# A change to a kernel

A Trainium2 kernel in raw Bass. Each change is traced through the code before it is run; then its result is given, and at the end why.

## The inputs

The reference program's inputs, by name, type and shape:

~~~text
x: float32 [4, 512, 256]
ctx_1024: float32 [4, 1601, 256]
L0_attn_Wq: float32 [256, 1024]
L0_attn_Wk: float32 [256, 1024]
L0_attn_Wv: float32 [256, 1024]
L0_attn_Wo: float32 [1024, 256]
L0_attn_bo: float32 [256]
L0_attn_rel_pos_bias: float32 [16, 256]
L0_xattn_Wq: float32 [256, 256]
L0_xattn_bq: float32 [256]
L0_xattn_Wkv: float32 [512, 256]
L0_xattn_bkv: float32 [512]
L0_xattn_q_gamma: float32 [16]
L0_xattn_k_gamma: float32 [16]
L0_ffn_classifier_weight: float32 [40, 256]
L0_ffn_e_score_correction_bias: float32 [40]
L0_ffn_gate_up_proj: float32 [40, 256, 256]
L0_ffn_down_proj: float32 [32, 256, 128]
~~~

## The kernel

This version passes the check below. Parts that the changes do not touch are left out, as marked.

~~~python
import math
from collections import namedtuple
from contextlib import ExitStack
import concourse.bass as bass
from concourse import mybir
F32 = mybir.dt.float32
F32R = mybir.dt.float32r
I32 = mybir.dt.int32
ALU = mybir.AluOpType
ACT = mybir.ActivationFunctionType
AX = mybir.AxisListType
P = 128
B, T, D = 4, 512, 256
KD = D // P
TT = T // P
H = 16
# ... lines 17 to 22 left out
XD = D // H
E_ROUTED, E_ALL, TOP_K, INTER = 32, 40, 6, 128
ROUTE_SCALE = 2.5
TILES = B * TT
LN_EPS = 1e-5
RMS_EPS = 1.1920928955078125e-07
RSQRT_MAGIC = 0x5F3759DF
REGION = B * T
N_TILES = TILES * TOP_K + E_ROUTED
IDLE = 1 + E_ROUTED * REGION
TRASH = IDLE + P
# ... lines 34 to 40 stand in the diff
    def then_wait(self, ins):
        self.n += 1
        ins.then_inc(self.sem, 1)
        self.eng.wait_ge(self.sem, self.n)
def rsqrt(dve, chain, out, x, tmp, done=None):
    chain.then_wait(dve.tensor_scalar(out.bitcast(I32), x.bitcast(I32), -0.5, float(RSQRT_MAGIC),
                                      ALU.mult, ALU.add))
    for step in range(3):
        chain.then_wait(dve.scalar_tensor_tensor(out=tmp, in0=out, scalar=-0.5, in1=out,
                                                 op0=ALU.mult, op1=ALU.mult))
        chain.then_wait(dve.tensor_tensor(tmp, tmp, x, ALU.mult))
        last = dve.scalar_tensor_tensor(out=out, in0=tmp, scalar=1.5, in1=out,
                                        op0=ALU.add, op1=ALU.mult)
        if step == 2 and done is not None:
            last.then_inc(done, 1)
        else:
            chain.then_wait(last)
def layernorm(dve, chain, out, x, tiles, stats, mean_var, var, rstd, tmp, done=None):
    for t in range(tiles):
        last = dve.bn_stats(stats[:, t, :], x[:, t, :])
    chain.then_wait(last)
    for t in range(tiles):
        last = dve.bn_aggr(mean_var[:, t, :], stats[:, t, :])
    chain.then_wait(last)
    chain.then_wait(dve.tensor_scalar(var, mean_var[:, 0:tiles, 1], LN_EPS, None, ALU.add))
    rsqrt(dve, chain, rstd, var, tmp)
    for t in range(tiles):
        last = dve.tensor_scalar(out[:, t, :], x[:, t, :], mean_var[:, t, 0:1], rstd[:, t:t + 1],
                                 ALU.subtract, ALU.mult)
        if done is not None and t % TT == TT - 1:
            last.then_inc(done, 1)
    return last
def self_attention(nc, held, x, wq, wk, wv, wo, bo, bias_rev, ext_scratch, x1, rows, parts):
    STEPS = PAIRS * TT
    LAG_T = 2
    LAG_PV = 4
    SLOTS = 6
# ... lines 78 to 81 left out
    LOAD_X_AT = 15
# ... lines 83 to 88 left out
    LAST = STEPS * B + LOAD_X_AT + 1
# ... lines 90 to 110 left out
    with ExitStack() as ctx:
        def sb(name, shape, dt=F32):
            return ctx.enter_context(nc.sbuf_tensor("sa_" + name, shape, dt))
        def bank(name):
            return ctx.enter_context(nc.psum_tensor("sa_" + name, [P, 512], F32))
        def sem(name):
            return held.enter_context(nc.semaphore("sa_" + name))
        ident = sb("ident", [P, P])
# ... lines 119 to 123 left out
        x_sb = sb("x", [P, TT, D])
# ... lines 125 to 135 left out
        stats = sb("stats", [P, TT, 6])
        mean_var = sb("mean_var", [P, TT, 2])
        var = sb("var", [P, TT])
        rstd = sb("rstd", [P, TT])
        tmp = sb("tmp", [P, TT])
# ... lines 141 to 162 left out
        xn_ready = sem("xn_ready")
# ... lines 164 to 180 left out
        filled = sem("filled")
# ... lines 182 to 184 left out
        def wait_out(eng, f):
            if act_out[f]:
                eng.wait_ge(fill_out_act, act_out[f])
            if dve_out[f]:
                eng.wait_ge(fill_out, dve_out[f])
# ... lines 190 to 531 left out
def cross_attention(nc, held, finished, psum_left, x1, ctx_t, wq_t, bq, wkv_t, bkv, q_gamma, k_gamma, x2, cls_t, score_bias, rows,
# ... lines 533 to 535 left out
    QUADS = H // 4
    KT = -(-M_KEYS // P)
    GROUPS = [(0, 4), (4, 8), (8, 12), (12, KT)]
    KB_OF = [0, 1, 0, 2]
    SLOTS = QUADS * KT
    LAG_PV = 2
# ... lines 542 to 545 left out
    SPAN_AT = [0, 400, 800, M_KEYS - SPAN]
# ... lines 547 to 565 left out
    LOAD_X_AT = 15
    STORE_AT = 6
    NORM_X_AT = 44
    O_AT = 4
    PRO_BANKS = [6, 7, 0, 1, 2, 3, 4, 5]
# ... lines 571 to 577 stand in the diff
    ROUTE_LOAD_AT = {(B - 2, 30): 0, (B - 2, 32): 1, (B - 1, 16): 2}
    ROUTE_NORM_AT = {(B - 2, 38): 0, (B - 1, 1): 1, (B - 1, 17): 2}
# ... lines 580 to 585 left out
    HUGE = 3.0e38
# ... lines 587 to 604 left out
    act_out, dve_out, prepared, before = {}, {}, {}, {}
    n_act = n_dve = 0
    for b in range(-1, B + 1):
        for s in slots_of(b):
            group = (b * SLOTS + s - LAG_PV) // KT
# ... lines 610 to 627 left out
    with ExitStack() as ctx:
        def sb(name, shape, dt=F32):
            return ctx.enter_context(nc.sbuf_tensor("xa_" + name, shape, dt))
        def sem(name):
            return held.enter_context(nc.semaphore("xa_" + name))
# ... lines 633 to 635 left out
        x_sb = sb("x", [P, TT, D])
# ... lines 637 to 647 left out
        ident = sb("ident", [P, P])
        ones = sb("ones", [P, P], F32R)
        stats = sb("stats", [P, TT, 6])
        mean_var = sb("mean_var", [P, TT, 2])
        var = sb("var", [P, TT])
        rstd = sb("rstd", [P, TT])
        tmp = sb("tmp", [P, TT])
# ... lines 655 to 671 left out
        o_norm = sb("o_norm", [P, TT, 4, XD])
# ... lines 673 to 680 left out
        packed = packed_area.rearrange("p (t w) -> p t w", w=ROW)
        meta = packed[:, :, D:].rearrange("p t (a k) -> p t a k", k=TOP_K)
# ... lines 683 to 691 left out
        picks, weights, choice = by_expert(raw[0][:], 0), by_expert(raw[0][:], 160), with_sentinels(raw[0][:], 320)
        place, left = by_expert(raw[1][:], 0), with_sentinels(raw[1][:], 160)
        ones_r, earlier_r, mask = piece(ct_hi[0][:], 0, P), piece(ct_hi[0][:], P, P), by_expert(ct_hi[0][:], 2 * P)
        counted = [piece(ct_hi[1][:], i * 200, 200) for i in range(2)]
        at = ROUTED * TT * ROW
        cls = piece(k_area[:], at, KD * E_ALL).rearrange("p (c e) -> p c e", c=KD)
        bias_row = piece(k_area[:], at + 80, E_ALL)
# ... lines 699 to 705 left out
        zero_w = sb("zero_w", [P, TT])
        banks = ctx.enter_context(nc.psum_tensor("xa_banks", [P, 8, 512], F32))
# ... lines 708 to 713 left out
        const_ready = sem("const_ready")
# ... lines 715 to 719 left out
        xn_ready = sem("xn_ready")
# ... lines 721 to 744 left out
        x2_part = sem("x2_part")
# ... lines 746 to 748 left out
        router_in = sem("router_in")
# ... lines 750 to 754 left out
        mask_ready = sem("mask_ready")
        row_ready = sem("row_ready")
# ... lines 757 to 762 left out
        def wait_out(eng, f):
            if act_out[f]:
                eng.wait_ge(prep_out_act, act_out[f])
            if dve_out[f]:
                eng.wait_ge(prep_out, dve_out[f])
# ... lines 768 to 828 left out
        def run_gpsimd(pool, more_consts):
# ... lines 830 to 898 left out
            def send(n):
# ... lines 900 to 902 left out
                pool.indirect_dma_start(
                    out=rows, out_offset=bass.IndirectOffsetOnAxis(ap=place_i[:, t, k:k + 1], axis=0),
                    in_=packed[:, t, :], in_offset=None).then_inc(sent[0], 16)
            pool.wait_ge(wkv_in, 16)
            chain.then_wait(pool.memset(ident[:], 0.0))
            chain.then_wait(pool.memset(xt[:, 0, 0:P], 0.0))
            pool.affine_select(out=ident[:], in_=ident[:], compare_op=ALU.not_equal, fill=1.0,
                               base=0, pattern=[[-1, P]], channel_multiplier=1
                               ).then_inc(const_ready, 1)
            pool.wait_ge(const_ready, 1)
            for j in range(4):
                chain.then_wait(pool.memset(xt[ROWS * j:ROWS * j + 1, 0, 0:P], 1.0))
            pool.tensor_copy(ones[:], xt[:, 0, 0:P]).then_inc(const_ready, 1)
            finished(pool)
            for v in v_one:
                last = pool.memset(v[:, :, :, XD:XD + 1], 1.0)
            last.then_inc(const_ready, 1)
            sends = 0
            for b in range(-1, B + 1):
                nb = b + 1
                for s in slots_of(b):
# ... lines 924 to 929 stand in the diff
                        cols = x_sb[:, :, (g % QUADS) * 4 * XD:(g % QUADS + 1) * 4 * XD]
                        pool.tensor_tensor(cols, cols, o_norm[:].rearrange("p t j d -> p t (j d)"),
                                           ALU.add).then_inc(x2_part, 1)
                    if 0 <= b < B and s == STORE_AT:
                        pool.wait_ge(x_in, 16 * (b + 1))
                        pool.tensor_tensor(x_sb[:], x_sb[:],
# ... lines 936 to 1263 left out
        def run_vector(dve):
# ... lines 1265 to 1368 left out
            def evacuate(b, s):
# ... lines 1370 to 1419 left out
                else:
                    group = (b * SLOTS + s) // KT - 1
                    heads = banks[:, bank, :].rearrange("p (t j d) -> p t j d", t=TT, j=4)
                    chain.then_wait(dve.reciprocal(rec[:], heads[:, :, :, XD:XD + 1]
                                                   .rearrange("p t j d -> p t (j d)")))
                    if group >= 1:
                        dve.wait_ge(x2_part, group)
# ... lines 1427 to 1432 stand in the diff
                          ).then_inc(xn_ready, 1)
            def shift(b):
                for n in range(2 * H * TT):
                    h, t, half = n // (2 * TT), n // 2 % TT, n % 2
                    dve.wait_ge(max_psum, 2 * H * TT * b + n + 1)
                    dve.tensor_reduce(maxima[:, h, t, half:half + 1],
                                      banks[:, 2 * (n % 2):2 * (n % 2) + 2, 0:SPAN],
                                      AX.XY, ALU.max).then_inc(max_ready, 1)
# ... lines 1441 to 1476 left out
            for b in range(-1, B + 1):
# ... lines 1478 to 1483 left out
                for s in slots_of(b):
# ... lines 1485 to 1488 left out
                    if j >= 0 and j % KT == KT - 1:
                        group = j // KT
# ... lines 1491 to 1511 left out
                    if s == GAIN_Q_AT:
                        dve.tensor_tensor(q_heads, q_heads, gain[:].unsqueeze(1)
                                          .to_broadcast([P, TT * H, XD]), ALU.mult
                                          ).then_inc(q_ready, 1)
                    if s == NORM_X_AT and nb + 1 < B:
                        normalise_x(nb + 1)
        def through(eng):
# ... lines 1519 to 1532 stand in the diff
    H_RING = 3
    W_RING = 3
    Y_RING = 16
    SCATTERS = 8
    SUM_LOADS = 8
    EARLY = 40
# ... lines 1539 to 1545 stand in the diff
    with ExitStack() as ctx:
        def sb(name, shape, dt=F32):
            return ctx.enter_context(nc.sbuf_tensor("mo_" + name, shape, dt))
        def skip(name, n=None):
            sb("skip_" + name, [P, (SKIPS[name] if n is None else n) // 4])
        def sem(name):
            return held.enter_context(nc.semaphore("mo_" + name))
        scores = sb("scores", [P, TT, E_ALL])
        ident = sb("ident", [P, P])
        ones = sb("ones", [P, P])
        ones_r = sb("ones_r", [P, P], F32R)
        earlier = sb("earlier", [P, P])
        earlier_r = sb("earlier_r", [P, P], F32R)
        numbers = sb("numbers", [P, E_ROUTED * TILES], I32)
        region_at = sb("region_at", [P, E_ALL])
        trash_at = sb("trash_at", [P, TT, TOP_K])
        spare_no = sb("spare_no", [P, TT, TOP_K])
        tile_no = sb("tile_no", [P, 1])
        spare_at = sb("spare_at", [P, N_TILES])
        skip("end_consts", 2560)
        skip("x")
        packed = sb("packed", [P, TT, ROW])
        xt = sb("xt", [P, KD, T])
        same = sb("same", [P, TT, TOP_K, E_ALL])
        choice = sb("choice", [P, TT, E_ALL + SENTINELS])
# ... lines 1571 to 1577 stand in the diff
        place_i = sb("place_i", [P, TT, TOP_K], I32)
        zero_w = sb("zero_w", [P, TT])
        stats = sb("stats", [P, TT, 6])
        mean_var = sb("mean_var", [P, TT, 2])
# ... lines 1582 to 1598 stand in the diff
        steer = sb("steer", [1, 2 * N_TILES], I32)
        skip("end_router", 5056)
        skip("to_send")
        xs = sb("xs", [P, X_RING, ROW])
        own = sb("own", [P, N_TILES, 2])
        dest = sb("dest", [P, N_TILES], I32)
        skip("end_rows", 64)
        w_all = sb("w_all", [P, E_ROUTED * (KD * 2 * INTER + D)])
        DOWN_AT = E_ROUTED * KD * 2 * INTER
        acc = sb("acc", [P, TT * LAST, D])
        xs_t = [sb(f"xs_t{i}", [P, KD, P]) for i in range(T_RING)]
        silu = [sb(f"silu{i}", [P, P]) for i in range(2)]
        gu = [sb(f"gu{i}", [P, KD * 2 * INTER]) for i in range(W_RING)]
        hidden_t = [sb(f"hidden_t{i}", [P, P]) for i in range(H_RING)]
        y = [sb(f"y{i}", [P, D]) for i in range(Y_RING)]
# ... lines 1614 to 1633 stand in the diff
        diag_ready = sem("diag_ready")
        diag_psum = sem("diag_psum")
        steer_ready = sem("steer_ready")
# ... lines 1637 to 1643 left out
        y_psum = sem("y_psum")
        own_ready = sem("own_ready")
# ... lines 1646 to 1652 stand in the diff
        meta = packed[:, :, D:].rearrange("p t (a k) -> p t a k", k=TOP_K)
        def tokens(t):
            return own_x[:, t - TT * LAST, :] if t >= TT * LAST else acc[:, t, :]
        def load_weights(sp, lo, hi):
            at, n = lo * KD * 2 * INTER, (hi - lo) * KD * 2 * INTER
            sp.dma_start(w_all[:, at:at + n], gate_up_p[:, at:at + n]).then_inc(w_in, 16)
# ... lines 1659 to 1661 left out
        def parts_landed(eng, t):
            eng.wait_ge(parts_in[t % SUM_LOADS], 16 * (t // SUM_LOADS + 1))
        def tile_landed(eng, t):
            eng.wait_ge(y_sent[t % SCATTERS], 16 * (t // SCATTERS + 1))
        def run_sync(sp):
            kept.through(sp)
            load_weights(sp, FIRST_WEIGHTS, E_ROUTED)
            for i in range(2):
                at = i * E_ROUTED // 2 * D
                sp.dma_start(w_all[:, DOWN_AT + at:DOWN_AT + at + E_ROUTED // 2 * D],
                             down_p[:, at:at + E_ROUTED // 2 * D]).then_inc(w_in, 16)
            kept.stored(sp)
            sp.wait_ge(sent[0], 16 * SENT_BEFORE)
            sp.wait_ge(steer_ready, 1)
# ... lines 1676 to 1682 stand in the diff
                    sp.wait_ge(own_ready, t - X_RING + 1)
                at = sp.value_load(steer[0:1, t:t + 1], min_val=1, max_val=IDLE)
                sp.dma_start(xs[:, t % X_RING, :], rows[bass.ds(at, P), :]).then_inc(xs_in[t % X_RING], 16)
            for i in range(SCATTERS):
                sp.wait_ge(y_sent[i], 16 * (N_TILES // SCATTERS))
            for t in range(TILES):
                at = SPARE + t * P * TOP_K
# ... lines 1690 to 1695 left out
            for b in range(B):
                sp.wait_ge(out_ready, 1 + max(SUM_ORDER.index(t) for t in range(TT * (b + 1))))
                sp.dma_start(out_v[:, TT * b:TT * (b + 1), :],
                             own_x[:] if b == LAST else acc[:, TT * b:TT * (b + 1), :]).then_inc(out_done, 16)
            sp.wait_ge(out_done, 16 * B)
        def more_consts(pool):
# ... lines 1702 to 1710 left out
            chain.then_wait(pool.memset(ident[:], 0.0))
            chain.then_wait(pool.affine_select(out=ident[:], in_=ident[:], compare_op=ALU.not_equal,
                                               fill=1.0, base=0, pattern=[[-1, P]], channel_multiplier=1))
            pool.memset(ones[:], 1.0).then_inc(const_ready, 1)
            pool.wait_ge(const_ready, 1)
            chain.then_wait(pool.tensor_copy(ones_r[:], ones[:]))
            chain.then_wait(pool.affine_select(out=earlier[:], in_=ones[:], compare_op=ALU.is_gt, fill=0.0,
                                               base=0, pattern=[[1, P]], channel_multiplier=-1))
            chain.then_wait(pool.tensor_copy(earlier_r[:], earlier[:]))
            chain.then_wait(pool.memset(region_at[:, E_ROUTED:], FAR))
            numbered(region_at[:, 0:E_ROUTED], [[REGION, E_ROUTED]], 1, 0)
            numbered(trash_at[:], [[P * TOP_K, TT], [P, TOP_K]], TRASH + TT * LAST * TOP_K * P, 1)
# ... lines 1723 to 1729 stand in the diff
            pool.wait_ge(own_ready, t + 1)
            pool.wait_ge(y_ready, t + 1)
            pool.indirect_dma_start(
# ... lines 1733 to 1738 stand in the diff
                pool.indirect_dma_start(
                    out=rows, out_offset=bass.IndirectOffsetOnAxis(ap=place_i[:, t, k:k + 1], axis=0),
                    in_=packed[:, t, :], in_offset=None).then_inc(sent[1], 16)
                if n >= ALONE:
                    send_tile(pool, n - ALONE)
            for t in range(TT * TOP_K - ALONE, N_TILES):
                send_tile(pool, t)
        def run_tensor(pe):
            def keep_busy(n):
# ... lines 1748 to 1760 stand in the diff
                    last = pe.matmul(banks[:, 4, t * E_ALL:(t + 1) * E_ALL], xt[:, c, t * P:(t + 1) * P],
# ... lines 1762 to 1780 stand in the diff
                pe.wait_ge(xs_in[t % X_RING], 16 * (t // X_RING + 1))
                if t >= 2:
                    pe.wait_ge(t_out, t - 1)
                for c in range(KD):
                    last = pe.transpose(banks[:, t % 2, c * P:(c + 1) * P],
                                        xs[:, t % X_RING, c * P:(c + 1) * P], ident[:])
                last.then_inc(t_psum, 1)
            def front(t):
# ... lines 1789 to 1792 left out
                for half in range(2):
                    for c in range(KD):
                        at = c * 2 * INTER + half * INTER
# ... lines 1796 to 1818 left out
            for n, t in enumerate(SUMS_PE):
# ... lines 1820 to 1822 left out
                for k in range(TOP_K):
                    at = (t * TOP_K + k) * D
                    last = pe.matmul(banks[:, n % 2, 0:D], ident[:], w_all[:, at:at + D],
# ... lines 1826 to 1836 stand in the diff
                    act.wait_ge(gu_psum, t - T_RING + 1)
                act.activation(xs_t[t % T_RING][:].rearrange("p c n -> p (c n)"), banks[:, t % 2, 0:KD * P],
                               ACT.Copy).then_inc(t_out, 1)
            def copy_weights(t):
                e = act.value_load(steer[0:1, N_TILES + t:N_TILES + t + 1], min_val=0, max_val=E_ROUTED - 1)
# ... lines 1842 to 1845 left out
            act.wait_ge(steer_ready, 1)
# ... lines 1847 to 1850 left out
            for t in range(N_TILES):
# ... lines 1852 to 1856 left out
                    act.wait_ge(h_ready, t - 1)
# ... lines 1858 to 1883 stand in the diff
            for t in range(TT):
                last = dve.max(top[:, t, :], choice[:, t, :])
            chain.then_wait(last)
# ... lines 1887 to 1952 stand in the diff
                                              .to_broadcast([P, TT, E_ALL]), ALU.add))
            chain.then_wait(dve.tensor_tensor(place[:], place[:], mask[:].bitcast(F32), ALU.mult))
# ... lines 1955 to 1957 left out
            chain.then_wait(dve.tensor_tensor(
                same[:], place[:].unsqueeze(2).to_broadcast([P, TT, TOP_K, E_ALL]),
                six[:, :, 0:TOP_K].unsqueeze(3).to_broadcast([P, TT, TOP_K, E_ALL]), ALU.is_equal))
            chain.then_wait(dve.tensor_tensor(
                same[:], same[:], weights[:].unsqueeze(2).to_broadcast([P, TT, TOP_K, E_ALL]), ALU.mult))
# ... lines 1963 to 1974 stand in the diff
                    dve.wait_ge(xs_in[n % X_RING], 16 * (n // X_RING + 1))
                chain.then_wait(dve.tensor_tensor(hit[:], xs[:, i:i + 2, D:D + TOP_K],
                                                  row_no[:, t:t + 2].unsqueeze(2).to_broadcast([P, 2, TOP_K]),
# ... lines 1978 to 1981 left out
                chain.then_wait(dve.tensor_reduce(own[:, t:t + 2, :], hits[:], AX.X, ALU.add))
# ... lines 1983 to 1996 left out
            for t in range(N_TILES):
# ... lines 1998 to 2000 left out
                if t >= 2:
# ... lines 2002 to 2009 stand in the diff
                    dve.wait_ge(sum_psum, n + 1)
                    dve.tensor_tensor(tokens(t), banks[:, n % 2, 0:D], tokens(t), ALU.add
                                      ).then_inc(out_ready, 1)
                    continue
# ... lines 2014 to 2020 left out
def decoder_layer(nc, x, ctx_t, wq, wk, wv, wo, bo, bias_rev, xwq_t, xbq, xwkv_t, xbkv, q_gamma,
# ... lines 2022 to 2024 left out
    x2 = nc.dram_tensor("x2", (B, T, D), F32).ap()
    rows = nc.dram_tensor("rows", (TRASH + TILES * TOP_K * P, ROW), F32).ap()
    parts = nc.dram_tensor("parts", (SPARE + B * T * TOP_K, D), F32).ap()
    with nc.sbuf_tensor("picked", [P, E_ALL], F32R) as picked, nc.semaphore("sent0") as sent0, \
            nc.semaphore("sent1") as sent1:
        layers(nc, x, wq, wk, wv, wo, bo, bias_rev, ext_scratch, x1, rows, parts, ctx_t, xwq_t, xbq, xwkv_t,
               xbkv, q_gamma, k_gamma, x2, cls_t, score_bias, picked, (sent0, sent1), gate_up_p, down_p, out)
def layers(nc, x, wq, wk, wv, wo, bo, bias_rev, ext_scratch, x1, rows, parts, ctx_t, xwq_t, xbq, xwkv_t,
           xbkv, q_gamma, k_gamma, x2, cls_t, score_bias, picked, sent, gate_up_p, down_p, out):
    with ExitStack() as held:
        own, weights_used, finished, psum_left = self_attention(
            nc, held, x, wq, wk, wv, wo, bo, bias_rev, ext_scratch, x1, rows, parts)
        cross, first_loads, first_halves, first_norm, kept = cross_attention(
# ... lines 2038 to 2103 left out
~~~

## The check

Each version is built for the chip and then run in the instruction-level simulator with its race detector on. The run must end, and the outputs must be finite and agree with the reference within bounds. A version can fail by a data race, a semaphore race, a deadlock, NaN or inf, wrong values, a read of memory that it has not written, or a refusal by the build. The simulator fills memory that was never written with NaN and refuses most reads of bytes that still belong to an earlier tile.

## Change 1, to the kernel above

~~~diff
--- before.py
+++ after.py
@@ -34,7 +34,7 @@
 SPARE = N_TILES * P
 ROW = D + 3 * TOP_K
 Programs = namedtuple("Programs", "sync gpsimd tensor scalar vector")
-Kept = namedtuple("Kept", "x_sb cls bias_row router_in through stored")
+Kept = namedtuple("Kept", "x_sb cls bias_row router_in through stored sent_ready")
 class Chain:
     def __init__(self, eng, sem):
         self.eng, self.sem, self.n = eng, sem, 0
@@ -571,7 +571,7 @@
     ROUTED = B - 1
     ROUTE = {(B - 2, 42): ("rx", 0, 0), (B - 2, 44): ("rx", 0, 1), (B - 2, 45): ("rl", 0, 0),
              (B - 2, 51): ("rk", 0, 0), (B - 1, 6): ("rx", 1, 0), (B - 1, 7): ("rx", 1, 1),
-             (B - 1, 10): ("rl", 1, 0), (B - 1, 15): ("rk", 1, 0), (B - 1, 22): ("rx", 2, 0),
+             (B - 1, 10): ("rl", 1, 0), (B - 1, 19): ("rk", 1, 0), (B - 1, 22): ("rx", 2, 0),
              (B - 1, 23): ("rx", 2, 1), (B - 1, 26): ("rl", 2, 0), (B - 1, 32): ("rk", 2, 0)}
     ROUTE_CONSTS_AT = (B - 2, 36)
     ROUTE_LOADS_AT = (B - 2, 30)
@@ -924,6 +924,8 @@
                     step = step_of(b, s)
                     if step is not None and step[0] == "o":
                         g = (b * SLOTS + s) // KT - 1
+                        if g == QUADS * B - 1:
+                            continue
                         if g % QUADS == 0:
                             pool.wait_ge(x_bv_ready, g // QUADS + 1)
                         wait_out(pool, fill_at[b, s])
@@ -1427,6 +1429,11 @@
                     dve.tensor_tensor(o_norm[:], heads[:, :, :, 0:XD],
                                       rec[:].unsqueeze(3).to_broadcast([P, TT, 4, XD]), ALU.mult
                                       ).then_inc(prep_out, 1)
+                    if group == QUADS * B - 1:
+                        wait_out(dve, f)
+                        cols = x_sb[:, :, (QUADS - 1) * 4 * XD:]
+                        dve.tensor_tensor(cols, cols, o_norm[:].rearrange("p t j d -> p t (j d)"), ALU.add
+                                          ).then_inc(x2_part, 1)
             def normalise_x(batch):
                 dve.wait_ge(x_norm_in, 16 * (batch + 1))
                 layernorm(dve, chain, xn, xn, TT, stats, mean_var, var[:], rstd[:], tmp[:]
@@ -1519,14 +1526,16 @@
             eng.wait_ge(x2_part, QUADS * B)
         def stored(eng):
             eng.wait_ge(xr_out, 16 * ROUTED)
+        def sent_ready(eng):
+            eng.wait_ge(row_ready, ROUTED)
         return (Programs(run_sync, run_gpsimd, run_tensor, run_scalar, run_vector), first_loads, first_halves,
-                first_norm, Kept(x_sb, cls, bias_row, router_in, through, stored))
+                first_norm, Kept(x_sb, cls, bias_row, router_in, through, stored, sent_ready))
 def experts(nc, held, kept, sent, x2, gate_up_p, down_p, rows, parts, picked, out):
     SENTINELS = 2
     LAST = B - 1
     HUGE = 3.0e38
     FAR = 1.0e6
-    TO_WHOLE = 1.5 * 2 ** 23
+    TO_TILES = 1.5 * 2 ** 23 * P
     ZEROS = 16
     X_RING = 6
     T_RING = 3
@@ -1539,7 +1548,9 @@
     AHEAD = 2
     SENT_BEFORE = LAST * TT * TOP_K
     ALONE = 12
+    TOKENS_AT = {56: 0, 72: 1, 88: 2}
     FIRST_WEIGHTS = 22
+    EARLY_STEPS = 24
     SKIPS = {"x": 4096, "to_send": 288 + 14 * D * 4}
     SUMS_PE = [t for t in range(TILES - 1) if t % 3 == 1]
     SUM_ORDER = sorted(range(TILES), key=lambda t: t + 2.5 if t in SUMS_PE else t)
@@ -1571,7 +1582,7 @@
         left = sb("left", [P, TT, E_ALL + SENTINELS])
         top = sb("top", [P, TT, 8])
         mask = sb("mask", [P, TT, E_ALL], F32R)
-        counted = sb("counted", [P, TT + 1, E_ALL], F32R)
+        counted = sb("counted", [P, TT, E_ALL], F32R)
         weights = sb("weights", [P, TT, E_ALL])
         place = sb("place", [P, TT, E_ALL])
         six = sb("six", [P, TT, 8])
@@ -1582,17 +1593,25 @@
         var = sb("var", [P, TT])
         rstd = sb("rstd", [P, TT])
         tmp = sb("tmp", [P, TT])
-        counts = sb("counts", [P, 2, E_ROUTED])
-        padded = [sb(f"padded{i}", [P, 2, ZEROS + E_ROUTED]) for i in range(3)]
-        is_early = sb("is_early", [P, 1])
+        counts = sb("counts", [P, E_ROUTED])
+        early_n = [sb(f"early_n{i}", [P, ZEROS + E_ROUTED]) for i in range(3)]
+        all_n = [sb(f"all_n{i}", [P, ZEROS + E_ROUTED]) for i in range(3)]
         is_late = sb("is_late", [P, 1])
-        slot_no = sb("slot_no", [P, 1])
+        late_rows = sb("late_rows", [P, 1])
+        caps = sb("caps", [P, 2])
         taken = sb("taken", [P, E_ROUTED])
-        ends = sb("ends", [P, 2, E_ROUTED])
-        steps = sb("steps", [P, 2, E_ROUTED])
+        swap = sb("swap", [P, E_ROUTED])
+        early_ends = sb("early_ends", [P, E_ROUTED])
+        early_steps = sb("early_steps", [P, E_ROUTED])
+        first_row = sb("first_row", [P, 2])
+        ends = sb("ends", [P, E_ROUTED])
+        steps = sb("steps", [P, E_ROUTED])
+        class_mean = sb("class_mean", [P, TT, E_ALL])
+        row_max = sb("row_max", [P, TT])
+        row_sum = sb("row_sum", [P, TT])
+        row_rec = sb("row_rec", [P, TT])
         below = sb("below", [P, 2, E_ROUTED])
         found = sb("found", [P, 2])
-        since = sb("since", [P, 1])
         at_e = sb("at_e", [P, 2])
         diag = sb("diag", [P, 2, P])
         row_no = sb("row_no", [P, N_TILES])
@@ -1614,20 +1633,22 @@
         hit = sb("hit", [P, 2, TOP_K])
         hits = sb("hits", [P, 2, 2, TOP_K])
         own_x = kept.x_sb
-        n_tiles = padded[2][:, :, ZEROS:]
         banks = ctx.enter_context(nc.psum_tensor("mo_banks", [P, 8, 512], F32))
         acc_in = sem("acc_in")
         w_in = sem("w_in")
         const_ready = sem("const_ready")
         pool_chain = sem("pool_chain")
         dve_chain = sem("dve_chain")
-        xn_ready = sem("xn_ready")
+        early_psum = sem("early_psum")
+        early_out = sem("early_out")
+        early_ready = sem("early_ready")
         xt_psum = sem("xt_psum")
         xt_out = sem("xt_out")
         lg_psum = sem("lg_psum")
         shifted = sem("shifted")
         exp_ready = sem("exp_ready")
         mask_ready = sem("mask_ready")
+        counted_ready = sem("counted_ready")
         rank_psum = sem("rank_psum")
         row_ready = sem("row_ready")
         count_psum = sem("count_psum")
@@ -1646,7 +1667,6 @@
         y_ready = sem("y_ready")
         y_sent = [sem(f"y_sent{i}") for i in range(SCATTERS)]
         parts_in = [sem(f"parts_in{i}") for i in range(SUM_LOADS)]
-        zero_done = sem("zero_done")
         out_ready = sem("out_ready")
         sum_psum = sem("sum_psum")
         out_done = sem("out_done")
@@ -1676,7 +1696,9 @@
             for t in range(N_TILES):
                 if t == EARLY:
                     sp.wait_ge(sent[1], 16 * TT * TOP_K)
-                    sp.dma_start(acc[:], x2.rearrange("b (t p) d -> p (b t) d", p=P)[:, 0:TT * LAST, :]
+                if t in TOKENS_AT:
+                    b = TOKENS_AT[t]
+                    sp.dma_start(acc[:, TT * b:TT * (b + 1), :], x2[b].rearrange("(t p) d -> p t d", p=P)
                                  ).then_inc(acc_in, 16)
                 if t >= X_RING:
                     sp.wait_ge(t_psum, t - X_RING + 1)
@@ -1723,7 +1745,51 @@
             numbered(spare_no[:], [[P * TOP_K, TT], [1, TOP_K]], SPARE + TT * LAST * P * TOP_K, TOP_K)
             numbered(tile_no[:], [[0, 1]], 0, 1)
             numbered(spare_at[:], [[P, N_TILES]], 0, 1)
+            chain.then_wait(pool.tensor_scalar(is_late[:], tile_no[:], float(EARLY), None, ALU.is_ge))
+            pool.tensor_scalar(late_rows[:], is_late[:], -float(P), None, ALU.mult)
+            pool.memset(caps[:, 0:1], float(IDLE))
+            pool.memset(caps[:, 1:2], float(E_ROUTED - 1))
+            pool.memset(first_row[:, 1:2], 0.0)
             pool.nop().then_inc(const_ready, 1)
+        def early_tiles(pool):
+            chain = Chain(pool, early_ready)
+            late = is_late[:].to_broadcast([P, E_ROUTED])
+            pool.memset(choice[:, :, E_ALL:], HUGE)
+            for i in range(3):
+                pool.memset(early_n[i][:, 0:ZEROS], 0.0)
+                last = pool.memset(all_n[i][:, 0:ZEROS], 0.0)
+            chain.then_wait(last)
+            pool.tensor_copy(counted[:, 0, :], picked[:].bitcast(F32))
+            chain.then_wait(pool.tensor_copy(meta[:, :, 2, :], spare_no[:]))
+            filled_n = early_n[2][:, ZEROS:]
+            pool.wait_ge(early_out, 1)
+            chain.then_wait(pool.tensor_scalar(counts[:], counts[:], 0.5 - 0.5 * P, TO_TILES, ALU.add, ALU.add))
+            chain.then_wait(pool.tensor_scalar(filled_n, counts[:], TO_TILES, 1.0 / P, ALU.subtract, ALU.mult))
+            held = early_n[2]
+            for i in range(5):
+                at = ZEROS - 2 ** i
+                chain.then_wait(pool.tensor_tensor(early_n[i % 2][:, ZEROS:], held[:, ZEROS:],
+                                                   held[:, at:at + E_ROUTED], ALU.add))
+                held = early_n[i % 2]
+            filled = held[:, ZEROS:]
+            chain.then_wait(pool.tensor_scalar(taken[:], filled, float(EARLY), None, ALU.min))
+            chain.then_wait(pool.tensor_tensor(swap[:], taken[:], filled, ALU.add))
+            chain.then_wait(pool.tensor_scalar(swap[:], swap[:], -1.0, float(EARLY), ALU.mult, ALU.add))
+            chain.then_wait(pool.tensor_tensor(swap[:], swap[:], late, ALU.mult))
+            chain.then_wait(pool.tensor_tensor(early_ends[:], swap[:], filled, ALU.add))
+            chain.then_wait(pool.tensor_copy(swap[:], filled_n))
+            chain.then_wait(pool.tensor_tensor(swap[:, 0:E_ROUTED - 1], swap[:, 0:E_ROUTED - 1], taken[:, 1:], ALU.add))
+            chain.then_wait(pool.tensor_tensor(swap[:, 0:E_ROUTED - 1], swap[:, 0:E_ROUTED - 1],
+                                               taken[:, 0:E_ROUTED - 1], ALU.subtract))
+            chain.then_wait(pool.tensor_tensor(swap[:], swap[:], late, ALU.mult))
+            chain.then_wait(pool.tensor_tensor(swap[:], swap[:], filled_n, ALU.subtract))
+            chain.then_wait(pool.tensor_scalar(early_steps[:], swap[:], float(P), float(REGION), ALU.mult, ALU.add))
+            chain.then_wait(pool.tensor_scalar(first_row[:, 0:1], taken[:, 0:1], -float(EARLY), None, ALU.add))
+            chain.then_wait(pool.tensor_tensor(first_row[:, 0:1], first_row[:, 0:1], is_late[:], ALU.mult))
+            chain.then_wait(pool.tensor_tensor(first_row[:, 0:1], first_row[:, 0:1], tile_no[:], ALU.add))
+            chain.then_wait(pool.tensor_scalar(first_row[:, 0:1], first_row[:, 0:1], float(P), 1.0,
+                                               ALU.mult, ALU.add))
+            return chain.n
         def send_tile(pool, t):
             if t >= SCATTERS:
                 tile_landed(pool, t - SCATTERS)
@@ -1733,6 +1799,9 @@
                 out=parts, out_offset=bass.IndirectOffsetOnAxis(ap=dest[:, t:t + 1], axis=0),
                 in_=y[t % Y_RING][:], in_offset=None).then_inc(y_sent[t % SCATTERS], 16)
         def run_gpsimd(pool):
+            kept.through(pool)
+            kept.stored(pool)
+            assert early_tiles(pool) == EARLY_STEPS
             pool.wait_ge(row_ready, 1)
             for n in range(TT * TOP_K):
                 t, k = divmod(n, TOP_K)
@@ -1748,13 +1817,20 @@
                 for _ in range(n):
                     pe.matmul(banks[:, 3, 0:P], ident[:], ident[:], start=True, stop=True)
             pe.wait_ge(const_ready, 2)
-            keep_busy(24)
-            pe.wait_ge(xn_ready, 1)
+            kept.sent_ready(pe)
+            pe.matmul(banks[:, 2, 0:E_ROUTED], ones_r[:], picked[:, 0:E_ROUTED], start=True, stop=True
+                      ).then_inc(early_psum, 1)
+            pe.wait_ge(kept.router_in, 32)
+            for c in range(KD):
+                last = pe.matmul(banks[:, 5, 0:E_ALL], ones[:], kept.cls[:, c, :], start=(c == 0), stop=(c == KD - 1))
+            last.then_inc(early_psum, 1)
+            keep_busy(3)
+            kept.through(pe)
             for c in range(KD):
                 for t in range(TT):
-                    last = pe.transpose(banks[:, c, t * P:(t + 1) * P], packed[:, t, c * P:(c + 1) * P], ident[:])
+                    last = pe.transpose(banks[:, c, t * P:(t + 1) * P], own_x[:, t, c * P:(c + 1) * P], ident[:])
                 last.then_inc(xt_psum, 1)
-            pe.wait_ge(kept.router_in, 32)
+            keep_busy(2)
             pe.wait_ge(xt_out, KD)
             for t in range(TT):
                 for c in range(KD):
@@ -1762,19 +1838,23 @@
                                      kept.cls[:, c, :], start=(c == 0), stop=(c == KD - 1))
             last.then_inc(lg_psum, 1)
             keep_busy(20)
+            pe.wait_ge(early_ready, 2)
             pe.wait_ge(mask_ready, 1)
-            pe.matmul(banks[:, 7, 0:E_ROUTED], ones_r[:], counted[:, 0, 0:E_ROUTED], start=True, stop=True)
-            pe.matmul(banks[:, 7, E_ROUTED:2 * E_ROUTED], ones_r[:], counted[:, TT, 0:E_ROUTED],
-                      start=True, stop=True).then_inc(count_psum, 1)
+            pe.matmul(banks[:, 7, 0:E_ROUTED], ones_r[:], counted[:, 0, 0:E_ROUTED], start=True, stop=False)
+            for t in range(TT):
+                last = pe.matmul(banks[:, 7, 0:E_ROUTED], ones_r[:], mask[:, t, 0:E_ROUTED],
+                                 start=False, stop=(t == TT - 1))
+            last.then_inc(count_psum, 1)
+            pe.wait_ge(counted_ready, 1)
             pe.matmul(banks[:, 6, 0:TT * E_ALL], earlier_r[:], mask[:].rearrange("p t e -> p (t e)"),
                       start=True, stop=False)
-            pe.matmul(banks[:, 6, 0:TT * E_ALL], ones_r[:], counted[:, 0:TT, :].rearrange("p t e -> p (t e)"),
+            pe.matmul(banks[:, 6, 0:TT * E_ALL], ones_r[:], counted[:].rearrange("p t e -> p (t e)"),
                       start=False, stop=True).then_inc(rank_psum, 1)
-            keep_busy(26)
+            keep_busy(8)
             pe.wait_ge(diag_ready, 1)
             pe.matmul(banks[:, 5, 0:2 * N_TILES], ones[:], diag[:].rearrange("p a t -> p (a t)"),
                       start=True, stop=True).then_inc(diag_psum, 1)
-            keep_busy(12)
+            keep_busy(16)
             pe.wait_ge(steer_ready, 1)
             pe.wait_ge(w_in, 16 * 5)
             def turn_rows(t):
@@ -1826,11 +1906,14 @@
                                      start=(k == 0), stop=(k == TOP_K - 1))
                 last.then_inc(sum_psum, 1)
         def run_scalar(act):
+            act.wait_ge(early_psum, 1)
+            act.activation(counts[:], banks[:, 2, 0:E_ROUTED], ACT.Copy).then_inc(early_out, 1)
             for c in range(KD):
                 act.wait_ge(xt_psum, c + 1)
                 act.activation(xt[:, c, :], banks[:, c, :], ACT.Copy).then_inc(xt_out, 1)
             act.wait_ge(shifted, 1)
             act.activation(scores[:], scores[:], ACT.Exp).then_inc(exp_ready, 1)
+            act.activation(silu[0][:, 0:1], scores[:, 0, 0:1], ACT.Silu)
             def copy_rows(t):
                 act.wait_ge(t_psum, t + 1)
                 if t >= T_RING:
@@ -1858,26 +1941,37 @@
                 act.activation(silu[t % 2][:], banks[:, 2 + t % 2, 0:P], ACT.Silu).then_inc(silu_ready, 1)
         def run_vector(dve):
             chain = Chain(dve, dve_chain)
+            def normalise(t):
+                return dve.tensor_scalar(packed[:, t, 0:D], own_x[:, t, :], mean_var[:, t, 0:1], rstd[:, t:t + 1],
+                                         ALU.subtract, ALU.mult)
             kept.through(dve)
             kept.stored(dve)
-            layernorm(dve, chain, packed[:, :, 0:D], own_x, TT, stats, mean_var, var[:], rstd[:], tmp[:]
-                      ).then_inc(xn_ready, 1)
-            dve.memset(choice[:, :, E_ALL:], HUGE)
-            for i in range(3):
-                dve.memset(padded[i][:, :, 0:ZEROS], 0.0)
-            dve.wait_ge(const_ready, 2)
-            dve.tensor_copy(counted[:, 0, :], picked[:].bitcast(F32))
-            dve.tensor_copy(meta[:, :, 2, :], spare_no[:])
+            for t in range(TT):
+                last = dve.bn_stats(stats[:, t, :], own_x[:, t, :])
+            chain.then_wait(last)
+            for t in range(TT):
+                last = dve.bn_aggr(mean_var[:, t, :], stats[:, t, :])
+            chain.then_wait(last)
+            dve.wait_ge(early_psum, 2)
+            dve.tensor_tensor(class_mean[:], banks[:, 5, 0:E_ALL].unsqueeze(1).to_broadcast([P, TT, E_ALL]),
+                              mean_var[:, :, 0:1].to_broadcast([P, TT, E_ALL]), ALU.mult)
+            chain.then_wait(dve.tensor_scalar(var[:], mean_var[:, 0:TT, 1], LN_EPS, None, ALU.add))
+            rsqrt(dve, chain, rstd[:], var[:], tmp[:])
             dve.wait_ge(lg_psum, 1)
             logits = banks[:, 4, 0:TT * E_ALL].rearrange("p (t e) -> p t e", e=E_ALL)
-            chain.then_wait(dve.tensor_reduce(tmp[:], logits, AX.X, ALU.max))
-            dve.tensor_tensor(scores[:], logits, tmp[:].unsqueeze(2).to_broadcast([P, TT, E_ALL]), ALU.subtract
+            chain.then_wait(dve.tensor_tensor(scores[:], logits, class_mean[:], ALU.subtract))
+            chain.then_wait(dve.tensor_reduce(row_max[:], scores[:], AX.X, ALU.max))
+            chain.then_wait(dve.tensor_tensor(scores[:], scores[:], row_max[:].unsqueeze(2)
+                                              .to_broadcast([P, TT, E_ALL]), ALU.subtract))
+            dve.tensor_tensor(scores[:], scores[:], rstd[:].unsqueeze(2).to_broadcast([P, TT, E_ALL]), ALU.mult
                               ).then_inc(shifted, 1)
+            normalise(0)
             dve.wait_ge(kept.router_in, 32)
+            dve.wait_ge(early_ready, 2)
             dve.wait_ge(exp_ready, 1)
-            chain.then_wait(dve.tensor_reduce(var[:], scores[:], AX.X, ALU.add))
-            chain.then_wait(dve.reciprocal(rstd[:], var[:]))
-            chain.then_wait(dve.tensor_tensor(scores[:], scores[:], rstd[:].unsqueeze(2)
+            chain.then_wait(dve.tensor_reduce(row_sum[:], scores[:], AX.X, ALU.add))
+            chain.then_wait(dve.reciprocal(row_rec[:], row_sum[:]))
+            chain.then_wait(dve.tensor_tensor(scores[:], scores[:], row_rec[:].unsqueeze(2)
                                               .to_broadcast([P, TT, E_ALL]), ALU.mult))
             chain.then_wait(dve.tensor_tensor(choice[:, :, 0:E_ALL], scores[:], kept.bias_row.unsqueeze(1)
                                               .to_broadcast([P, TT, E_ALL]), ALU.add))
@@ -1887,66 +1981,47 @@
             for t in range(TT):
                 last = dve.match_replace(left[:, t, :], top[:, t, :], choice[:, t, :], -HUGE)
             chain.then_wait(last)
-            chain.then_wait(dve.tensor_tensor(mask[:], left[:, :, 0:E_ALL], choice[:, :, 0:E_ALL],
-                                              ALU.not_equal))
-            dve.wait_ge(const_ready, 2)
-            dve.memset(steps[:, 1, E_ROUTED - 1:], 0.0)
-            dve.tensor_scalar(is_early[:], tile_no[:], float(EARLY), None, ALU.is_lt)
-            chain.then_wait(dve.tensor_scalar(is_late[:], tile_no[:], float(EARLY), None, ALU.is_ge))
-            chain.then_wait(dve.scalar_tensor_tensor(out=slot_no[:], in0=is_late[:], scalar=-float(EARLY),
-                                                     in1=tile_no[:], op0=ALU.mult, op1=ALU.add))
-            for t in range(TT):
+            dve.tensor_tensor(mask[:], left[:, :, 0:E_ALL], choice[:, :, 0:E_ALL], ALU.not_equal
+                              ).then_inc(mask_ready, 1)
+            dve.wait_ge(mask_ready, 1)
+            for t in range(TT - 1):
                 last = dve.tensor_tensor(counted[:, t + 1, :], counted[:, t, :].bitcast(F32),
                                          mask[:, t, :].bitcast(F32), ALU.add)
-                if t == TT - 1:
-                    last.then_inc(mask_ready, 1)
-                else:
+                if t < TT - 2:
                     chain.then_wait(last)
+            last.then_inc(counted_ready, 1)
+            n_tiles = all_n[2][:, ZEROS:]
+            dve.wait_ge(count_psum, 1)
+            chain.then_wait(dve.tensor_scalar(ends[:], banks[:, 7, 0:E_ROUTED], 0.5 * P - 0.5, TO_TILES,
+                                              ALU.add, ALU.add))
+            chain.then_wait(dve.tensor_scalar(n_tiles, ends[:], TO_TILES, 1.0 / P, ALU.subtract, ALU.mult))
+            held = all_n[2]
+            for i in range(5):
+                at = ZEROS - 2 ** i
+                chain.then_wait(dve.tensor_tensor(all_n[i % 2][:, ZEROS:], held[:, ZEROS:],
+                                                  held[:, at:at + E_ROUTED], ALU.add))
+                held = all_n[i % 2]
+            all_tiles = held[:, ZEROS:]
+            dve.wait_ge(early_ready, EARLY_STEPS)
+            dve.scalar_tensor_tensor(out=steps[:], in0=n_tiles, scalar=late_rows[:], in1=early_steps[:],
+                                     op0=ALU.mult, op1=ALU.add)
+            chain.then_wait(dve.scalar_tensor_tensor(out=ends[:], in0=all_tiles, scalar=is_late[:],
+                                                     in1=early_ends[:], op0=ALU.mult, op1=ALU.add))
+            chain.then_wait(dve.tensor_scalar(below[:, 1, :], ends[:], tile_no[:], None, ALU.is_le))
+            chain.then_wait(dve.tensor_tensor(below[:, 0, :], below[:, 1, :], steps[:], ALU.mult))
+            chain.then_wait(dve.tensor_reduce(found[:], below[:], AX.X, ALU.add))
+            chain.then_wait(dve.tensor_tensor(found[:], found[:], first_row[:], ALU.add))
+            chain.then_wait(dve.tensor_tensor(at_e[:], found[:], caps[:], ALU.min))
+            dve.tensor_tensor(diag[:], ident[:].unsqueeze(1).to_broadcast([P, 2, P]),
+                              at_e[:].unsqueeze(2).to_broadcast([P, 2, P]), ALU.mult).then_inc(diag_ready, 1)
+            normalise(1)
             dve.scalar_tensor_tensor(out=weights[:], in0=mask[:].bitcast(F32), scalar=ROUTE_SCALE, in1=scores[:],
                                      op0=ALU.mult, op1=ALU.mult)
-            dve.wait_ge(count_psum, 1)
-            dve.tensor_scalar(counts[:, 0, :], banks[:, 7, 0:E_ROUTED], 1.0 / P, 0.5 / P - 0.5, ALU.mult, ALU.add)
-            chain.then_wait(dve.tensor_scalar(counts[:, 1, :], banks[:, 7, E_ROUTED:2 * E_ROUTED], 1.0 / P,
-                                              0.5 - 0.5 / P, ALU.mult, ALU.add))
-            chain.then_wait(dve.tensor_scalar(counts[:], counts[:], TO_WHOLE, None, ALU.add))
-            chain.then_wait(dve.tensor_scalar(n_tiles, counts[:], TO_WHOLE, None, ALU.subtract))
-            held = padded[2]
-            for i in range(5):
-                at = ZEROS - 2 ** i
-                chain.then_wait(dve.tensor_tensor(padded[i % 2][:, :, ZEROS:], held[:, :, ZEROS:],
-                                                  held[:, :, at:at + E_ROUTED], ALU.add))
-                held = padded[i % 2]
-            filled, all_tiles = held[:, 0, ZEROS:], held[:, 1, ZEROS:]
-            chain.then_wait(dve.tensor_scalar(taken[:], filled, float(EARLY), None, ALU.min))
-            dve.scalar_tensor_tensor(out=slot_no[:], in0=taken[:, 0:1], scalar=is_late[:], in1=slot_no[:],
-                                     op0=ALU.mult, op1=ALU.add)
-            dve.tensor_tensor(steps[:, 1, 0:E_ROUTED - 1], taken[:, 1:], taken[:, 0:E_ROUTED - 1], ALU.subtract)
-            chain.then_wait(dve.scalar_tensor_tensor(out=ends[:, 1, :], in0=all_tiles, scalar=float(EARLY),
-                                                     in1=taken[:], op0=ALU.add, op1=ALU.subtract))
-            chain.then_wait(dve.tensor_tensor(steps[:, 1, :], steps[:, 1, :], n_tiles[:, 1, :], ALU.subtract))
-            dve.tensor_tensor(ends[:, 0, :], filled, ends[:, 1, :], ALU.subtract)
-            chain.then_wait(dve.scalar_tensor_tensor(out=steps[:, 0, :], in0=n_tiles[:, 0, :], scalar=-1.0,
-                                                     in1=steps[:, 1, :], op0=ALU.mult, op1=ALU.subtract))
-            dve.scalar_tensor_tensor(out=ends[:, 0, :], in0=ends[:, 0, :], scalar=is_early[:], in1=ends[:, 1, :],
-                                     op0=ALU.mult, op1=ALU.add)
-            chain.then_wait(dve.scalar_tensor_tensor(out=steps[:, 0, :], in0=steps[:, 0, :], scalar=is_early[:],
-                                                     in1=steps[:, 1, :], op0=ALU.mult, op1=ALU.add))
-            chain.then_wait(dve.tensor_scalar(below[:, 0, :], ends[:, 0, :], tile_no[:], None, ALU.is_le))
-            chain.then_wait(dve.tensor_tensor(below[:, 1, :], below[:, 0, :], steps[:, 0, :], ALU.mult))
-            chain.then_wait(dve.tensor_reduce(found[:], below[:], AX.X, ALU.add))
-            chain.then_wait(dve.tensor_tensor(since[:], slot_no[:], found[:, 1:2], ALU.add))
-            chain.then_wait(dve.tensor_scalar(since[:], since[:], float(P), 1.0, ALU.mult, ALU.add))
-            chain.then_wait(dve.scalar_tensor_tensor(out=at_e[:, 0:1], in0=found[:, 0:1], scalar=float(REGION),
-                                                     in1=since[:], op0=ALU.mult, op1=ALU.add))
-            dve.tensor_scalar(at_e[:, 1:2], found[:, 0:1], float(E_ROUTED - 1), None, ALU.min)
-            chain.then_wait(dve.tensor_scalar(at_e[:, 0:1], at_e[:, 0:1], float(IDLE), None, ALU.min))
-            dve.tensor_tensor(diag[:], ident[:].unsqueeze(1).to_broadcast([P, 2, P]),
-                              at_e[:].unsqueeze(2).to_broadcast([P, 2, P]), ALU.mult).then_inc(diag_ready, 1)
             dve.wait_ge(diag_psum, 1)
-            dve.tensor_copy(steer[:], banks[0:1, 5, 0:2 * N_TILES])
-            dve.tensor_scalar(row_no[:], banks[:, 5, 0:N_TILES], tile_no[:], None, ALU.add
-                              ).then_inc(steer_ready, 1)
-            dve.wait_ge(steer_ready, 1)
+            dve.tensor_copy(steer[:], banks[0:1, 5, 0:2 * N_TILES]).then_inc(steer_ready, 1)
+            chain.then_wait(dve.tensor_scalar(row_no[:], banks[:, 5, 0:N_TILES], tile_no[:], None, ALU.add))
+            normalise(2)
+            normalise(3)
             dve.wait_ge(rank_psum, 1)
             ranks = banks[:, 6, 0:TT * E_ALL].rearrange("p (t e) -> p t e", e=E_ALL)
             chain.then_wait(dve.tensor_tensor(place[:], ranks, region_at[:].unsqueeze(1)
@@ -1963,12 +2038,6 @@
             chain.then_wait(dve.tensor_tensor(meta[:, :, 0, :], six[:, :, 0:TOP_K], trash_at[:], ALU.min))
             dve.tensor_copy(place_i[:], meta[:, :, 0, :])
             dve.tensor_reduce(meta[:, :, 1, :], same[:], AX.X, ALU.add).then_inc(row_ready, 1)
-            chain.then_wait(dve.tensor_reduce(zero_w[:], weights[:, :, E_ROUTED:], AX.X, ALU.add))
-            for t in range(TT):
-                last = dve.scalar_tensor_tensor(out=own_x[:, t, :], in0=packed[:, t, 0:D],
-                                                scalar=zero_w[:, t:t + 1], in1=own_x[:, t, :],
-                                                op0=ALU.mult, op1=ALU.add)
-            last.then_inc(zero_done, 1)
             def owned(t):
                 i = t % X_RING
                 for n in (t, t + 1):
@@ -2002,8 +2071,13 @@
                     weigh(t - 2)
             weigh(N_TILES - 2)
             weigh(N_TILES - 1)
-            dve.wait_ge(zero_done, 1)
-            dve.wait_ge(acc_in, 16)
+            chain.then_wait(dve.tensor_reduce(zero_w[:], weights[:, :, E_ROUTED:], AX.X, ALU.add))
+            for t in range(TT):
+                last = dve.scalar_tensor_tensor(out=own_x[:, t, :], in0=packed[:, t, 0:D],
+                                                scalar=zero_w[:, t:t + 1], in1=own_x[:, t, :],
+                                                op0=ALU.mult, op1=ALU.add)
+            chain.then_wait(last)
+            dve.wait_ge(acc_in, 16 * LAST)
             for t in SUM_ORDER:
                 if t in SUMS_PE:
                     n = SUMS_PE.index(t)
~~~

### Trace

1. Hunks in order.
 - `Kept` gains `sent_ready`. `ROUTE` moves `("rk", 1, 0)` from slot 15 to slot 19.
 - Pool skips group 15's add into `x_sb`. Vector does it in `evacuate` and increments `x2_part`.
 - `TO_TILES`, `TOKENS_AT`, `EARLY_STEPS` are new, and `counted` shrinks. `counts`, `early_n`, `all_n`, `caps`, `swap`, `first_row`, `class_mean`, `row_*` and others are allocated.
 - `early_psum`, `early_out`, `early_ready`, `counted_ready` arrive. `xn_ready` and `zero_done` leave.
 - Sync loads `acc` in three parts.
 - Pool gains constants and `early_tiles`.
 - Tensor gains matmuls into banks 2 and 5, transposes raw `own_x`, and accumulates bank 7.
 - Scalar copies `counts` and adds a one-column Silu.
 - Vector's normalisation, softmax, tile search and zero-weight sum are rearranged.

2. Group 15. Can `x2_part` be met by the wrong increments? Pool gives groups 0 to 14, 15 increments. Vector runs `dve.wait_ge(x2_part, group)` with group 15, then writes `o_norm`, waits through `wait_out(dve, f)`, adds columns 192:256 and increments to 16. `through` waits for 16. Pool's `x_bv_ready` wait at group 12 reaches Vector through the value 15. The count closes. Group 15 falls at b = 4, so the printed `0 <= b < B` block loses nothing to `continue`. Lines after it are left out, as are the definition of `f` and the users of slot 19.

3. Does `early_tiles` return 24? Memsets 1, `meta` copy 2, two roundings 4, five prefix trips 9, `taken` 10, three `swap` steps 13, `early_ends` 14, `swap` copy 15, add 16, subtract 17, late 18, minus `filled_n` 19, `early_steps` 20, four `first_row` steps 24. The assertion holds. Tensor's `early_ready` 2 covers `counted[:, 0, :]`, issued before the copy that gives 2. Vector's wait for 24 covers `early_ends`, `early_steps`, `first_row`. The removed `const_ready` waits on Vector are replaced by these Pool increments, which come after the constants.

4. Arithmetic. `TO_TILES` is 1.5 * 2^30, where fp32 spacing is 128. For 127 picks, 127 - 63.5 = 63.5 rounds to 0; for 128, 64.5 rounds to 128. The ceiling form turns 1 into 64.5, rounded to 128, and 128 into 191.5, rounded to 128. No tie occurs. For an early tile `early_steps` is REGION - P * `filled_n`. For a late tile it is REGION + P * (next taken - taken), and `late_rows` subtracts P times all tiles. The last late entry cancels to REGION. Ends give `filled` or EARLY - taken + all. These are the old formulas multiplied out.

5. PSUM. Bank 2 is written by Tensor and read by Scalar after `early_psum` 1. Bank 5 is read by Vector after 2, and `diag` goes there only after `diag_ready`, later on Vector. Bank 7 starts with `start=True` on the column group and continues with `start=False` four times; one group is open there. Bank 6 has its own group. The last cross-attention readers of banks 2 and 5 are in omitted lines, so this place remains unproved.

6. Logits. Raw x times cls minus mean times the column sum of cls, less the maximum, times `rstd`, equals the normalised logits less their maximum. `class_mean` precedes chain-waited instructions on Vector. The softmax now uses `row_sum` and `row_rec`, so `rstd` survives for `normalise(1)` to `normalise(3)`. `packed` columns are finished before the final zero-weight sum and before `row_ready`. `acc_in` gets 48 from three loads, matching `16 * LAST`.

7. Space. From `counted` to `since` the router area grows by 536 bytes if allocations are packed. `end_router` and `to_send` are adjacent fillers, so a shift of 536 keeps the start of the sending area inside filler. The constants `is_late`, `caps` and `first_row[:, 1:2]` now lie after `skip("x")` and are written by `more_consts`, whose call site is left out. Scalar's write of `xt` no longer follows a `stored` wait; the address of the stored buffer is also left out. Neither can be decided.

8. Scalar's added instruction and its neighbours:
`act.activation(scores[:], scores[:], ACT.Exp).then_inc(exp_ready, 1)`
`act.activation(silu[0][:, 0:1], scores[:, 0, 0:1], ACT.Silu)`
Is the read of `scores[:, 0, 0]` ordered after the Exp's write? No wait lies between. The Trainium skill's Vector page says a same-engine read after write needs a semaphore, and reports a stale read also for a Scalar accumulator output used by the next instruction. FIFO issue does not supply completion. Elsewhere the kernel waits on its own engine for such pairs, as `dve.wait_ge(mask_ready, 1)` does after `mask`. Here nothing does.

9. Is that same read ordered before the next write of `scores`? Vector runs `dve.wait_ge(exp_ready, 1)`, then `row_sum`, `row_rec`, and `tensor_tensor(scores[:], scores[:], row_rec...)`, which writes 160 columns including column 0. `exp_ready` reaches 1 when the Exp completes, before the Silu's read is known complete. The Silu increments nothing. Vector's later waits `early_ready` and `router_in` come from Pool and a DMA. So a Scalar read and a Vector write of the same 4 bytes per partition have no path between them. The value read is a dummy, and `silu[0]` is rewritten before use, so outputs are not harmed; the accesses are still unordered.

10. Weighing. The counts, the rounding and the `x2_part` handover close. The overlay questions rest on unseen lines. The Silu table warm-up is unordered on both sides in printed code, on every schedule, against the preceding Exp and against Vector's scaling of `scores`. It also comes before any output value could be compared. The forecast is a report from the race detector on `scores`.

Verdict before the run: it fails with a data race (chance of passing: 22 in 100).

### Result

The version failed with a data race.

~~~text
RaceCondition: Single-core race (core 0)
READ(mo_scores) without proper synchronization with prior op WRITE(mo_scores) which is Activation instruction #1050, but this READ is only synchronized with Activation instructions through #1049.
Prior Instruction I-27607 : ACT Activation wait:S[mo_shifted]>=1 out=[dt.float32@mo_scores_set:[[160, 128], [1, 160]]] in=[dt.float32@mo_scores_set:[[160, 128], [1, 160]], 0, 1, 0] func=ActivationFunctionType.Exp  update:S[mo_exp_ready]++1
Current Instruction I-27608 : ACT Activation out=[dt.float32@mo_silu0_set:[[128, 128], [1, 1]]] in=[dt.float32@mo_scores_set:[[160, 128], [1, 1]], 0, 1, 0] func=ActivationFunctionType.Silu 
~~~

## Trying a fix

Steps 8 and 9 found this fault: I-27608, the Silu, reads `mo_scores` while synchronised only through #1049, and I-27607, the Exp, is #1050. A wait would cure only step 8, so the dummy input becomes `row_max`, complete before `shifted` and never rewritten.

~~~diff
--- before.py
+++ after.py
@@ -1914,5 +1914,5 @@
             act.wait_ge(shifted, 1)
             act.activation(scores[:], scores[:], ACT.Exp).then_inc(exp_ready, 1)
-            act.activation(silu[0][:, 0:1], scores[:, 0, 0:1], ACT.Silu)
+            act.activation(silu[0][:, 0:1], row_max[:, 0:1], ACT.Silu)
             def copy_rows(t):
                 act.wait_ge(t_psum, t + 1)
~~~

Vector chain-waits the `row_max` reduction before the instruction that raises `shifted`, and Scalar has already waited for `shifted`. No later line writes `row_max`, so both orders of steps 8 and 9 are settled without a new count or byte. The dummy write to `silu[0]` precedes the first real one by way of `t_out` and Tensor. The main risk is a second fault hidden behind this early stop, in the tile search, overlay or shifted addresses. Chance of passing: 77 in 100.

The patched version passed the check.

The run confirms that reading `row_max[:, 0:1]` removes the report and that no other one appears; it was not run on a chip. The patch cures the fault, adds no wait and gives up nothing: the warm-up stays behind the Exp. That the dummy write to `silu[0]` is ordered "by way of `t_out` and Tensor" rests partly on left-out lines of `front`. The feared hidden fault did not show.

## Why change 1 failed

The deciding rule is that a later instruction on one engine may start before an earlier write has landed. The Trainium skill's Vector page says that a same-engine read after write is not made safe by program order. Before the change the Exp was the only printed Scalar access to `scores`, and Vector waited for `exp_ready` before it touched the buffer again.

The Silu result is a dummy that the real Silu overwrites before use. A stale value would reach no output; this was not run on a chip.

The trace in hindsight. The forecast was right, and step 8 decided it. Step 9 has one false phrase, "Vector's later waits `early_ready` and `router_in`": the waits for `router_in` 32 and `early_ready` 2 stand before `dve.wait_ge(exp_ready, 1)`, and between that wait and the write of `scores` stand only Vector's own chain waits. Its conclusion holds in the printed lines, though the message names only the pair of step 8; the patched version has neither. Recounts hold: 24 Pool steps, 16 `x2_part` increments, 48 for `acc_in`, 160 columns, and 536 bytes under step 7's stated packing. Steps 2, 5 and 7 left doubts on left-out lines. The patched version keeps the code that they discuss, the constants after `skip("x")` included, and passes, so none of those doubts is a fault that the check finds.

To carry over. When a dummy ScalarE activation is added to load a table early, check its input like any real read: the read must be ordered after any preceding write of that buffer, one on ScalarE itself included (there by a wait or an explicit drain), and a later writer on another engine needs a wait that covers the dummy's read as well.
